# A change to a kernel

A Trainium2 kernel in Tile. Each change is traced through the code before it is run; then its result is given, and at the end why.

## The inputs

From the reference program:

~~~python
kernel_name = 'mk_gnn_resnorm_d2_gnn_r8_989f23'
~~~

The reference program's inputs, by name, type and shape:

~~~text
x: float32 [12500, 64]
src: int32 [400000]
dst: int32 [400000]
edge_attr_64: float32 [400000, 64]
L0_gnn_W1_l: float32 [64, 64]
L0_gnn_b1_l: float32 [64]
L0_gnn_W1_r: float32 [64, 64]
L0_gnn_W2_l: float32 [64, 64]
L0_gnn_b2_l: float32 [64]
L0_gnn_W2_r: float32 [64, 64]
L1_gnn_Wq: float32 [64, 64]
L1_gnn_bq: float32 [64]
L1_gnn_Wk: float32 [64, 64]
L1_gnn_bk: float32 [64]
L1_gnn_We: float32 [64, 64]
L1_gnn_be: float32 [64]
L1_gnn_Wv: float32 [64, 64]
L1_gnn_bv: float32 [64]
~~~

## The kernel

This version passes the check below. Parts that the changes do not touch are left out, as marked.

~~~python
from contextlib import ExitStack
import numpy as np
import concourse.bass as bass
import concourse.tile as tile
from concourse import mybir
from concourse._compat import with_exitstack
from concourse.bass import ds
from concourse.masks import make_identity
F32 = mybir.dt.float32
F16 = mybir.dt.float16
BF16 = mybir.dt.bfloat16
I32 = mybir.dt.int32
AF = mybir.ActivationFunctionType
ALU = mybir.AluOpType
AX = mybir.AxisListType
ET = mybir.EngineType
PSUM = bass.MemoryType.PSUM
DRAM = bass.MemoryType.DRAM
P = 128
D = 64
H = 4
DH = D // H
TPG = 25
WIN = 256
WIN_LOG2 = 8
NBB = 7
EPS = 1e-5
N_NODES = 12500
# ... lines 29 to 39 stand in the diff
SPAN = ((0.87, 8.0), (0.94, 8.0))
TT = 5
GW = 52
MARGIN = 1600
BACK = 256
def edges_before(d):
    return N_EDGES * (min(d, N_NODES) / N_NODES) ** 0.5
def windows_of(block):
    best, cut = [0.0] + [1e30] * P, [None] * (P + 1)
    for a in range(P):
        for n in range(1, min(DMAX, P - a) + 1):
            m = edges_before(block * P + a + n) - edges_before(block * P + a)
            t = int(-(-(m + 5 * m ** 0.5 + 2) // P))
            cost = t * (263 + 25.5 * n)
            if (block == 0 or t <= 2) and best[a] + cost < best[a + n]:
                best[a + n], cut[a + n] = best[a] + cost, (a, n, t)
    found, a = [], P
    while a:
        found.append(cut[a])
        a = cut[a][0]
    return found[::-1]
class Plan:
    def __init__(self, b0, b1):
        self.blocks, pieces = [], []
        for b in range(b0, b1):
            of_block = []
            for a, n, t in windows_of(b):
                of_block.append((a, n, len(pieces), t))
                pieces += [(b * P + a, j) for j in range(t)]
            self.blocks.append(of_block)
        self.batches = []
        for q in range(0, len(pieces), P):
            part = pieces[q:q + P]
            lo = max(0, int(edges_before(part[0][0]) // P) - 16)
            hi = min(NT, int(edges_before(part[-1][0]) // P) + 17)
            self.batches.append((lo, hi - lo, any(j for _, j in part)))
        pieces += [(N_NODES, 0)] * (-len(pieces) % P)
        self.table = np.array([[d, d * NB, 0, j, j + 1] for d, j in pieces], np.float32)
        self.table = self.table.reshape(-1, P, PLAN).transpose(1, 0, 2)
PLANS = Plan(0, B1), Plan(B1, B2)
PLAN_TABLE = np.ascontiguousarray(np.concatenate([p.table for p in PLANS], axis=1))
def first_group(block):
    return int((edges_before(block * P) - MARGIN) // (TT * P))
@with_exitstack
def tile_gnn(ctx: ExitStack, tc, x, src, dst, edge, W1l, b1l, W1r, W2l, b2l, W2r,
             Wq, bq, Wk, bk, We, be, Wv, bv, plan, out):
    nc = tc.nc
    N, E = N_NODES, N_EDGES
    assert x.shape[0] == N and src.shape[0] == E
    TS = sum(CUT)
    ES = TS * P
    assert E == SG * ES
    NP = NB * P
    TMAX = max(CUT)
    groups = []
    for g in range(SG):
        for j in range(2):
            t0 = 0 if j == 0 else CUT[0]
            w = int(SPAN[j][0] * (g + 1) + SPAN[j][1]) + 1
            groups.append((2 * g + j, g * ES + t0 * P, g * TS + t0, CUT[j], min(P, w + w % 2)))
    G0 = first_group(B1)
    NG = NT // TT - G0
    BASE = B1 * P - BACK
    NACC = NP - BASE + GW
    dram = ctx.enter_context(tc.tile_pool(name="dram", bufs=1, space=DRAM))
# ... lines 105 to 109 left out
    t1_tab = dram.tile([NP, 3 * F1], BF16, name="t1_tab")
    t2_tab = dram.tile([NP, 3 * F1], BF16, name="t2_tab")
    e_tab = dram.tile([ROWS, 2, P], F32, name="e_tab")
    f_tab = dram.tile([NT], F32, name="f_tab")
    f2_tab = dram.tile([2 * SG], F32, name="f2_tab")
    f5_tab = dram.tile([NT // TT], F32, name="f5_tab")
    a_tabs = [dram.tile([P, NB * P], BF16, name=f"a_tab{b}") for b in range(B1)]
    fast = ctx.enter_context(ExitStack())
    const = fast.enter_context(tc.tile_pool(name="const", bufs=1))
    def rows(table, b, nb):
        return table[b * P:(b + nb) * P, :].rearrange("(b p) d -> p b d", p=P)
    ident = const.tile([P, P], F32, name="ident")
    make_identity(nc, ident)
    iota = const.tile([P, P], F32, name="iota")
    nc.gpsimd.iota(iota, pattern=[[1, P]], base=0, channel_multiplier=0, allow_small_or_imprecise_dtypes=True)
    part = const.tile([P, 1], F32, name="part")
    nc.gpsimd.iota(part, pattern=[[0, 1]], base=0, channel_multiplier=1, allow_small_or_imprecise_dtypes=True)
# ... lines 127 to 148 left out
    with tc.tile_pool(name="prep", bufs=1) as prep, \
            tc.tile_pool(name="prep_ps", bufs=1, space=PSUM) as pps:
# ... lines 151 to 159 left out
        nc.sync.dma_start(f_tab.rearrange("(g t) -> g t", t=TS), firsts)
        f5 = prep.tile([SG, TS // TT], F32, name="f5")
        nc.vector.tensor_copy(f5, firsts.rearrange("g (a t) -> g a t", t=TT)[:, :, 0])
        nc.sync.dma_start(f5_tab.rearrange("(g t) -> g t", t=TS // TT), f5)
# ... lines 164 to 167 left out
        hi_i = prep.tile([SG, ES], I32, name="hi_i")
        nc.vector.tensor_scalar(hi_i, s_a, 7, None, op0=ALU.arith_shift_right)
        e_sb = prep.tile([SG, TS, 2, P], F32, name="e_sb")
        nc.vector.scalar_tensor_tensor(
            e_sb[:, :, 0, :], d_a[:, :ES].rearrange("g (t e) -> g t e", e=P), float(NB),
            hi_i.rearrange("g (t e) -> g t e", e=P), op0=ALU.mult, op1=ALU.add)
        nc.vector.tensor_scalar(s_a, s_a, P - 1, None, op0=ALU.bitwise_and)
        nc.vector.tensor_copy(e_sb[:, :, 1, :], s_a.rearrange("g (t e) -> g t e", e=P))
        nc.sync.dma_start(e_tab[:NT].rearrange("(g t) k e -> g t k e", t=TS), e_sb)
        none = prep.tile([ROWS - NT, 2, P], F32, name="none")
        nc.vector.memset(none, float(NB * NP))
        nc.sync.dma_start(e_tab[NT:], none)
        ws = prep.tile([D, 8, D], F32, name="ws")
        for i, w in enumerate((W1l, W1r, W2l, W2r, Wk, Wv, Wq, We)):
# ... lines 182 to 189 left out
        nc.vector.tensor_tensor(be_f, be_f, be_b[:, 0, :], ALU.subtract)
        nc.vector.tensor_copy(be_b[:, 1, :], be_f)
        nc.vector.tensor_tensor(be_b[:, 2, :], be_f, be_b[:, 1, :], ALU.subtract)
# ... lines 193 to 195 left out
        nc.vector.tensor_copy(be8, be_3.rearrange("k (o d) -> k o d", o=1).to_broadcast([3, 8, D]))
        wt = pps.tile([D, 8, D], F32, name="wt")
        for i in range(8):
            nc.tensor.transpose(wt[:, i, :], ws[:, i, :], ident[:D, :D])
        for i, to in enumerate((w1[:D, :D], w1[:D, D:], w2[:D, :D], w2[:D, D:], wkvq[:D, 0:D],
                                wkvq[:D, D:2 * D], wkvq[:D, 2 * D:], we2[:D, :D])):
            nc.vector.tensor_copy(to, wt[:, i, :])
# ... lines 203 to 206 left out
        for j, a, b in ((0, 0, CUT[0] * P - 1), (1, CUT[0] * P, ES - 1)):
            nc.vector.tensor_sub(span[:, 0:1], d_a[:, b:b + 1], d_a[:, a:a + 1])
            nc.vector.tensor_scalar(span[:, 1:2], part[:SG, :], SPAN[j][0], SPAN[j][0] + SPAN[j][1],
                                    op0=ALU.mult, op1=ALU.add)
            nc.vector.tensor_tensor(bad[:SG, 1 + j:2 + j], span[:, 0:1], span[:, 1:2], ALU.is_gt)
        for col, block in ((3, B1), (4, B2)):
            e = first_group(block) * TT * P - 1
            at = d_a[e // ES:e // ES + 1, e % ES:e % ES + 1]
            edge_d = prep.tile([1, 1], I32, name=f"edge_d{block}")
            nc.sync.dma_start(edge_d, dst[e:e + 1].rearrange("(o e) -> o e", o=1))
            nc.vector.tensor_scalar(bad[0:1, col:col + 1], edge_d, float(block * P), None, op0=ALU.is_ge)
    nc.sync.dma_start(startb, f2_tab.rearrange("(o n) -> o n", o=1).to_broadcast([P, 2 * SG]))
    nc.vector.tensor_copy(start_i, startb[0:1, :, :])
    def gather_rows(to, table, idx):
        nc.gpsimd.indirect_dma_start(out=to, out_offset=None, in_=table,
                                     in_offset=bass.IndirectOffsetOnAxis(ap=idx, axis=0))
    def layer_norm(work, y, nb, to, most):
        def per_row(a):
            return a[:, :nb].rearrange("p (b o) -> p b o", o=1).to_broadcast([P, nb, D])
        m = work.tile([P, most], F32, name="ln_m")
# ... lines 227 to 253 stand in the diff
    ps = sage.enter_context(tc.tile_pool(name="ps", bufs=1, space=PSUM))
    def with_ones(tile):
        nc.gpsimd.memset(tile[:, :, D:D + 1], 1.0)
        for i in (1, 2):
            nc.gpsimd.memset(tile[:, :, i * F1 + D:i * F1 + F1], 0.0)
        return tile
    feats = with_ones(big.tile([P, NB, 3 * F1], BF16, name="feats"))
    outgoing = [with_ones(big.tile([P, 4, 3 * F1], BF16, name=f"outgoing{i}")) for i in range(2)]
    iota16 = big.tile([P, NB * DMAX], F16, name="iota16")
    nc.gpsimd.iota(iota16, pattern=[[1, NB * DMAX]], base=0, channel_multiplier=0,
                   allow_small_or_imprecise_dtypes=True)
    plan_sb = big.tile([P, PLAN_TABLE.shape[1], PLAN], F32, name="plan_sb")
    nc.sync.dma_start(plan_sb, plan)
    acc = big.tile([F1, NACC], F32, name="acc")
    s_t = big.tile([P, NG, TT], I32, name="s_t")
    d_t = big.tile([P, NG, TT], F16, name="d_t")
    start5 = big.tile([P, NG], F32, name="start5")
    at5 = big.tile([1, NG], I32, name="at5")
    nc.sync.dma_start(start5, f5_tab[G0:].rearrange("(o n) -> o n", o=1).to_broadcast([P, NG]))
    at5_f = big.tile([1, NG], F32, name="at5_f")
    nc.vector.tensor_scalar(at5_f, start5[0:1, :], float(BASE), 0.0, op0=ALU.subtract, op1=ALU.max)
    nc.vector.tensor_copy(at5, at5_f)
    nc.vector.tensor_scalar(at5_f, start5[0:1, :], float(BASE), None, op0=ALU.is_lt)
# ... lines 277 to 341 stand in the diff
                            ALU.is_equal)
                        build.low = low
                    hot = work.tile([P, NB * DMAX], BF16, name="hot", bufs=6)[:, :NB * n]
# ... lines 345 to 427 stand in the diff
    def to_columns(a, nb):
# ... lines 429 to 439 stand in the diff
        for i in range(nb):
            nc.tensor.matmul(both[:, i, :], columns[:, i * P:(i + 1) * P], w, start=True, stop=True)
        return both
    def by_part(a):
        return a.rearrange("p b (k d) -> p b k d", k=3)[:, :, :, :D]
    def load_x(to, b, nb):
        full = min(nb, N // P - b)
        if full:
            nc.sync.dma_start(to[:, :full, :], rows(x, b, full))
        if full < nb:
            nc.vector.memset(to[:, full, :], 0.0)
            nc.sync.dma_start(to[:N % P, full, :], x[N - N % P:, :])
# ... lines 452 to 466 stand in the diff
        nc.sync.dma_start(r, r1_tab[:, b:b + nb, :])
        nc.vector.tensor_copy(cnt[:, b:b + nb], sums[:, :, D])
        nc.vector.tensor_scalar(rec[:, b:b + nb], cnt[:, b:b + nb], 1.0, None, op0=ALU.max)
        nc.vector.reciprocal(rec[:, b:b + nb], rec[:, b:b + nb])
# ... lines 471 to 487 stand in the diff
        nc.sync.dma_start(r, r2_tab[:, b:b + nb, :])
        x_b = work.tile([P, 4, D], F32, name="x_b")[:, :nb, :]
        load_x(x_b, b, nb)
        y = work.tile([P, 4, D], F32, name="h")[:, :nb, :]
        nc.vector.tensor_copy(raw[:, b:b + nb], sums[:, :, D])
# ... lines 493 to 503 stand in the diff
        for i in range(0, nb, 2):
            n = min(2, nb - i)
# ... lines 506 to 644 stand in the diff
    big = fast.enter_context(tc.tile_pool(name="attn_big", bufs=1))
    acc = big.tile([D, NP + P], F32, name="acc_a")
    startp = big.tile([P, SG, 2], F32, name="startp")
    nc.vector.tensor_scalar(startp, startb, part, None, op0=ALU.add)
    s_i = big.tile([P, SG, TS], I32, name="s_i")
    drel = big.tile([P, SG, TS], F32, name="drel")
    with tc.tile_pool(name="ends", bufs=2) as ends_pool:
        step = 25
        for g in range(0, SG, step):
            d_i = ends_pool.tile([P, step, TS], I32, name="d_i")
            for ends, to in ((src, s_i[:, g:g + step, :]), (dst, d_i)):
                v = ends.rearrange("(g e) -> g e", e=ES)[g:g + step, :]
                for j, a in ((0, 0), (1, CUT[0])):
                    nc.sync.dma_start(to[:, :, a:a + CUT[j]],
                                      v[:, a * P:(a + CUT[j]) * P].rearrange("g (p t) -> p g t", p=P))
            for j, a in ((0, 0), (1, CUT[0])):
                nc.vector.tensor_tensor(drel[:, g:g + step, a:a + CUT[j]], d_i[:, :, a:a + CUT[j]],
                                        startb[:, g:g + step, j:j + 1].to_broadcast([P, step, CUT[j]]), ALU.subtract)
    nc.vector.memset(acc[:, :NP // 2], 0.0)
    nc.gpsimd.memset(acc[:, NP // 2:], 0.0)
    def one_hot(pool, group):
# ... lines 666 to 668 left out
        nc.vector.tensor_tensor(hot, iota[:, :W].rearrange("p (o w) -> p o w", o=1).to_broadcast([P, T, W]),
                                d.to_broadcast([P, T, W]), ALU.is_equal)
        return hot
    def start_of(group, engine):
        i = group[0]
        return nc.values_load(start_i.rearrange("o g j -> o (g j)")[0:1, i:i + 1], engines=[engine],
                              min_val=0, max_val=N - 1,
                              skip_runtime_bounds_check_because="a destination is one of the N nodes")
    def window_sums(ps, group, msg, hot):
        i, e0, c, T, W = group
        sums = ps.tile([D, P], F32, name="sums", bufs=2)[:, :W]
        for t in range(T):
            nc.tensor.matmul(sums, msg[:, t, :], hot[:, t, :], start=(t == 0), stop=(t == T - 1))
        into = acc[:, ds(start_of(group, ET.DVE), W)]
        nc.vector.tensor_tensor(into, into, sums, ALU.add)
    def attend(work, ps, group, got):
# ... lines 685 to 687 left out
        for a in range(0, T, 8):
            n = min(8, T - a)
            turned = ps.tile([P, 4, P], F32, name="turned", bufs=2)
            eaT = work.tile([P, 4, P], F32, name="eaT", bufs=2)
            ee = ps.tile([P, 8, D], F32, name="ee", bufs=2)
            qe = ps.tile([P, 8, D], F32, name="qe", bufs=2)
            pairs = [(j, min(2, n - j)) for j in range(0, n, 2)]
            for j, m in pairs:
                nc.tensor.transpose(turned[:m * D, j // 2, :],
                                    ea[:, a + j:a + j + m, :].rearrange("p t d -> p (t d)"), ident)
# ... lines 698 to 701 left out
            whole = n // 2
            if whole:
                nc.scalar.copy(eaT[:, :whole, :], turned[:, :whole, :])
            if n % 2:
                nc.scalar.copy(eaT[:D, whole, :], turned[:D, whole, :])
# ... lines 707 to 713 left out
        nc.vector.tensor_reduce(score, prod[:, :T, :].rearrange("p t (h d) -> p (t h) d", h=H), AX.X, ALU.add)
        nc.vector.tensor_scalar(score, score, -5.0, 5.0, op0=ALU.max, op1=ALU.min)
        nc.scalar.activation(score, score, AF.Exp)
        msg = work.tile([P, TMAX, D], F32, name="msg", bufs=2)
        nc.vector.tensor_tensor(
            msg[:, :T, :].rearrange("p t (h d) -> p t h d", h=H),
            kv[:, :T, D:].rearrange("p t (h d) -> p t h d", h=H),
            score.rearrange("p (t h o) -> p t h o", h=H, o=1).to_broadcast([P, T, H, DH]), ALU.mult)
        return msg
    with tc.tile_pool(name="attn_work", bufs=3) as work, \
            tc.tile_pool(name="attn_ps", bufs=1, space=PSUM) as ps:
        before = None
        for group in groups:
            i, e0, c, T, W = group
            kv = work.tile([P, TMAX, 2 * D], F32, name="kv", bufs=4)
            for t in range(T):
                gather_rows(kv[:, t, :], kv_tab, s_i.rearrange("p g t -> p (g t)")[:, c + t:c + t + 1])
            ea = work.tile([P, TMAX, D], F32, name="ea")
            nc.sync.dma_start(ea[:, :T, :], edge[e0:e0 + T * P, :].rearrange("(p t) d -> p t d", p=P))
            d_row = work.tile([P, TMAX * P], I32, name="d_row", bufs=2)[:W, :T * P]
            nc.sync.dma_start(d_row, dst[e0:e0 + T * P].rearrange("(o e) -> o e", o=1).to_broadcast([W, T * P]))
            qw = work.tile([P, 3 * D], BF16, name="qw")[:W, :]
            nc.sync.dma_start(qw, q_tab[ds(start_of(group, ET.SP), W), :])
            hotT = work.tile([P, TMAX * P], BF16, name="hotT", bufs=2)[:W, :T * P]
            nc.vector.tensor_scalar(hotT, d_row, startp.rearrange("p g j -> p (g j)")[:W, i:i + 1], None,
                                    op0=ALU.is_equal)
            hot = one_hot(work, group)
            got = kv, ea, hotT.rearrange("w (p t) -> w p t", t=T), qw
            msg = attend(work, ps, group, got)
            if before:
                window_sums(ps, *before)
            before = group, msg, hot
        window_sums(ps, *before)
    with tc.tile_pool(name="u3", bufs=3) as work, tc.tile_pool(name="u3_ps", bufs=2, space=PSUM) as ps:
        for b in range(0, NB, 7):
            nb = min(7, NB - b)
            back = ps.tile([P, 8, D], F32, name="back")
            for i in range(nb):
                nc.tensor.transpose(back[:, i, :], acc[:, (b + i) * P:(b + i + 1) * P], ident[:D, :D])
            y = work.tile([P, 8, D], F32, name="y")[:, :nb, :]
# ... lines 754 to 761 stand in the diff
            if full < nb:
                nc.sync.dma_start(out[N - N % P:, :], o[:N % P, full, :])
        one = work.tile([P, 1], F32, name="one")
        nc.vector.tensor_reduce(one, bad, AX.X, ALU.max)
        turned = ps.tile([1, P], F32, name="turned_bad", bufs=1)
        nc.tensor.transpose(turned, one, ident)
        bad_f = work.tile([1, 1], F32, name="bad_f")
        nc.vector.tensor_reduce(bad_f, turned, AX.X, ALU.max)
        nc.vector.tensor_copy(bad_i, bad_f)
    unfit = nc.values_load(bad_i[0:1, 0:1], min_val=0, max_val=1,
                           skip_runtime_bounds_check_because="the result of comparisons")
    fast.close()
    with tc.If(unfit > 0):
        general_gnn(tc, x, src, dst, edge, W1l, b1l, W1r, W2l, b2l, W2r, Wq, bq, Wk, bk, We, be, Wv, bv, out)
@with_exitstack
def general_gnn(ctx: ExitStack, tc, x, src, dst, edge, W1l, b1l, W1r, W2l, b2l, W2r,
             Wq, bq, Wk, bk, We, be, Wv, bv, out):
    nc = tc.nc
    N = x.shape[0]
    E = src.shape[0]
    NG = E // (P * TPG)
    assert E == NG * P * TPG and NG <= P
    NB = -(-N // P)
    NP = NB * P
    NACC = NP + WIN
    batches = [(b, min(NBB, NB - b)) for b in range(0, NB, NBB)]
    src_g = src.rearrange("(g p t) -> g p t", p=P, t=TPG)
    dst_g = dst.rearrange("(g p t) -> g p t", p=P, t=TPG)
    edge_g = edge.rearrange("(g p t) d -> g p t d", p=P, t=TPG)
    const = ctx.enter_context(tc.tile_pool(name="g_const", bufs=1))
    big = ctx.enter_context(tc.tile_pool(name="g_big", bufs=1))
    dram = ctx.enter_context(tc.tile_pool(name="g_dram", bufs=1, space=DRAM))
# ... lines 794 to 796 left out
    def rows(table, b, nb):
        return table[b * P:(b + nb) * P, :].rearrange("(b p) d -> p b d", p=P)
    ident = const.tile([P, P], F32, name="ident")
    make_identity(nc, ident)
    iota_i = const.tile([P, WIN], I32, name="iota_i")
    nc.gpsimd.iota(iota_i, pattern=[[1, WIN]], base=0, channel_multiplier=0)
    iota = const.tile([P, WIN], F32, name="iota")
    nc.vector.tensor_copy(iota, iota_i)
# ... lines 805 to 818 left out
    startb = const.tile([P, NG], F32, name="startb")
    start_i = const.tile([1, NG], I32, name="start_i")
    more_i = const.tile([1, NG], I32, name="more_i")
    any_i = const.tile([1, 1], I32, name="any_i")
    rec = const.tile([P, NB], F32, name="rec")
    acc = big.tile([D + 1, NACC], F32, name="acc")
    x_sb = big.tile([P, NB, D], F32, name="x_sb")
    with tc.tile_pool(name="g_prep", bufs=1) as prep, \
            tc.tile_pool(name="g_prep_ps", bufs=1, space=PSUM) as pps:
        d_i = prep.tile([P, NG, TPG], I32, name="d_i")
# ... lines 829 to 840 left out
        for i, to in enumerate((w1l[:D, :D], w1r[:D, :], w2l, w2r[:D, :], wkvq[:D, 0:D],
                                wkvq[:D, D:2 * D], wkvq[:D, 2 * D:], we2[:D, :D])):
# ... lines 843 to 846 left out
        lo = prep.tile([P, NG], F32, name="lo")
# ... lines 848 to 850 left out
        ends = []
        for part, op in ((lo, ALU.min), (hi, ALU.max)):
            turned = pps.tile([NG, P], F32, name=f"turned_{op.name}")
            nc.tensor.transpose(turned, part, ident)
            col = prep.tile([NG, 1], F32, name=f"col_{op.name}")
# ... lines 856 to 871 left out
    def window_sums(pools, msg, width, dst_rel, start):
        work, ps = pools
        sums = ps.tile([D + 1, WIN], F32, name="sums", bufs=2)
# ... lines 875 to 887 left out
    def edge_sums(name, width, load, gather, messages, work_bufs):
        nc.vector.memset(acc[:, :NACC // 2], 0.0)
        nc.gpsimd.memset(acc[:, NACC // 2:], 0.0)
        with tc.tile_pool(name=f"g_{name}_work", bufs=work_bufs) as work, \
                tc.tile_pool(name=f"g_{name}_ps", bufs=1, space=PSUM) as ps, \
                tc.tile_pool(name=f"g_{name}_pipe", bufs=1) as pipe_pool:
            pools = work, ps
            def compute(pipe, g, got):
                msg, dst_rel = messages(pools, got)
# ... lines 897 to 901 left out
        left = nc.values_load(any_i[0:1, 0:1], min_val=0, max_val=N,
                              skip_runtime_bounds_check_because="a difference of two nodes, shifted")
        with tc.If(left > 0):
            with tc.tile_pool(name=f"g_{name}_more", bufs=1) as work, \
                    tc.tile_pool(name=f"g_{name}_more_ps", bufs=1, space=PSUM) as ps:
                pools = work, ps
                with tc.For_i(0, NG, 1) as g:
                    got = gather(work.tile, g, load(work.tile, g))
                    msg, dst_rel = messages(pools, got)
                    more = nc.values_load(more_i[0:1, ds(g, 1)], min_val=0, max_val=N // WIN,
                                          skip_runtime_bounds_check_because="nodes of a group over WIN")
                    start = start_of(g, [ET.DVE])
                    with tc.For_i(0, more, 1) as w:
                        nc.vector.tensor_scalar(dst_rel, dst_rel, float(WIN), None, op0=ALU.subtract)
                        at = nc.s_assert_within(start + (w + 1) * WIN, 0, N - 1, skip_runtime_bounds_check_because=(
                            "the group's last window starts at or before its greatest destination"))
                        window_sums(pools, msg, width, dst_rel, at)
    def gather_rows(to, table, idx, t):
        nc.gpsimd.indirect_dma_start(
            out=to, out_offset=None, in_=table,
            in_offset=bass.IndirectOffsetOnAxis(ap=idx[:, t:t + 1], axis=0))
# ... lines 923 to 928 left out
    def sage_sums(name, table, counted):
        def gather(make, g, got):
            si, di = got
            msg = make([P, TPG, D + 1], F32, name="msg")
# ... lines 933 to 938 left out
    def to_rows(tr, fT, b, nb, a):
        turned = tr.tile([D, NBB * P], F32, name="turned")
# ... lines 941 to 943 left out
    def layer_norm(work, y, nb, to):
        def per_row(a):
            return a[:, :nb].rearrange("p (b o) -> p b o", o=1).to_broadcast([P, nb, D])
        m = work.tile([P, NBB], F32, name="ln_m")
        nc.vector.tensor_reduce(m[:, :nb], y, AX.X, ALU.add)
        nc.vector.tensor_scalar(m[:, :nb], m[:, :nb], 1.0 / D, None, op0=ALU.mult)
        nc.vector.tensor_tensor(y, y, per_row(m), ALU.subtract)
        sq = work.tile([P, NBB, D], F32, name="ln_sq")
        nc.scalar.activation(sq[:, :nb, :], y, AF.Square)
        v = work.tile([P, NBB], F32, name="ln_v")
        nc.vector.tensor_reduce(v[:, :nb], sq[:, :nb, :], AX.X, ALU.add)
        nc.scalar.activation(v[:, :nb], v[:, :nb], AF.Sqrt, bias=eps, scale=1.0 / D)
        nc.vector.reciprocal(v[:, :nb], v[:, :nb])
        nc.vector.tensor_tensor(to, y, per_row(v), ALU.mult)
    with tc.tile_pool(name="g_feat", bufs=1) as feat:
        fT = feat.tile([D + 1, NP], F32, name="fT")
        nc.vector.memset(fT[D:D + 1, :], 1.0)
        with tc.tile_pool(name="g_x_ps", bufs=2, space=PSUM) as tr:
# ... lines 962 to 970 left out
        with tc.tile_pool(name="g_u1", bufs=3) as work, \
                tc.tile_pool(name="g_u1_ps", bufs=2, space=PSUM) as ps:
            for b, nb in batches:
                left = ps.tile([P, NBB, D + 1], F32, name="left")
# ... lines 975 to 990 left out
        with tc.tile_pool(name="g_u2", bufs=2) as work, \
                tc.tile_pool(name="g_u2_ps", bufs=1, space=PSUM) as ps:
            for b, nb in batches:
                left = ps.tile([P, NBB, D], F32, name="left")
# ... lines 995 to 999 left out
                x_b = x_sb[:, b:b + nb, :]
# ... lines 1001 to 1030 left out
    def attend(pools, got):
        work, ps = pools
# ... lines 1033 to 1035 left out
        for c in range(0, TPG, 8):
            n = min(8, TPG - c)
            turned = ps.tile([P, 4, P], F32, name="turned", bufs=2)
# ... lines 1039 to 1054 left out
        msg = work.tile([P, TPG, D], F32, name="msg", bufs=1)
# ... lines 1056 to 1061 left out
    with tc.tile_pool(name="g_u3", bufs=3) as work, tc.tile_pool(name="g_u3_ps", bufs=2, space=PSUM) as ps:
        for b, nb in batches:
# ... lines 1064 to 1078 left out
def kernel(**inputs):
# ... lines 1080 to 1086 left out
    for name in _INS:
        a = _np.ascontiguousarray(inputs[name])
        arrays[f"in_{name}_dram"] = a
        args.append(nc.dram_tensor(f"in_{name}_dram", a.shape, _mybir.dt.from_np(a.dtype), kind="ExternalInput").ap())
    arrays["plan_dram"] = PLAN_TABLE
    args.append(nc.dram_tensor("plan_dram", PLAN_TABLE.shape, _mybir.dt.from_np(PLAN_TABLE.dtype), kind="ExternalInput").ap())
# ... lines 1093 to 1097 left out
~~~

## The check

Each version is built for the chip and then run in the instruction-level simulator with its race detector on. The run must end, and the outputs must be finite and agree with the reference within bounds. A version can fail by a data race, a semaphore race, a deadlock, NaN or inf, wrong values, a read of memory that it has not written, or a refusal by the build. The simulator fills memory that was never written with NaN and refuses most reads of bytes that still belong to an earlier tile. Tile gives a tile its slot at its first write; tiles of one tag take their slots in the order in which the code first writes them, while other ready work may be reordered; a deadlock over slots is found when the kernel is built.

## Change 1, to the kernel above

~~~diff
--- before.py
+++ after.py
@@ -29,11 +29,12 @@
 N_EDGES = 400000
 NB = -(-N_NODES // P)
 NT = N_EDGES // P
-B1 = 40
+B1 = 44
 B2 = 68
 DMAX = 5
 F1 = D + 1
 ROWS = NT + 40
+QUARTERS = [(s, min(25, NB - s)) for s in range(0, NB, 25)]
 PLAN = 5
 SG = 125
 CUT = (12, 13)
@@ -227,27 +228,24 @@
         nc.vector.tensor_reduce(m[:, :nb], y, AX.X, ALU.add)
         nc.vector.tensor_scalar(m[:, :nb], m[:, :nb], 1.0 / D, None, op0=ALU.mult)
         nc.vector.tensor_tensor(y, y, per_row(m), ALU.subtract)
-        yield
-        sq = work.tile([P, most, D], F32, name="ln_sq")
+        sq = work.tile([P, most, D], F32, name="ln_sq", bufs=1)
         nc.scalar.activation(sq[:, :nb, :], y, AF.Square)
-        yield
         v = work.tile([P, most], F32, name="ln_v")
         nc.vector.tensor_reduce(v[:, :nb], sq[:, :nb, :], AX.X, ALU.add)
-        yield
         nc.scalar.activation(v[:, :nb], v[:, :nb], AF.Sqrt, bias=eps, scale=1.0 / D)
-        yield
         nc.vector.reciprocal(v[:, :nb], v[:, :nb])
         nc.vector.tensor_tensor(to, y, per_row(v), ALU.mult)
     def per_node(r, b, nb):
         return r[:, b:b + nb].rearrange("p (b o) -> p b o", o=1).to_broadcast([P, nb, D])
-    class Tasks:
-        def add(self, task):
-            for _ in task:
-                pass
-        def tick(self):
-            pass
-        def drain(self):
-            pass
+    def together(*streams):
+        going = [[gen, total, until, 0.0] for gen, total, until in streams]
+        while going:
+            first = min(going, key=lambda g: g[3] / g[1] * g[2])
+            cost = next(first[0], None)
+            if cost is None:
+                going.remove(first)
+            else:
+                first[3] += cost
     sage = fast.enter_context(ExitStack())
     big = sage.enter_context(tc.tile_pool(name="big", bufs=1))
     work = sage.enter_context(tc.tile_pool(name="work", bufs=2))
@@ -277,65 +275,52 @@
     nc.vector.tensor_reduce(bad[0:1, 5:6], at5_f, AX.X, ALU.max)
     def misc():
         return ps.tile([P, 512], F32, name="misc", bufs=2)
-    def pieces_of(pl, b, k, columns):
+    def pieces_of(pl, b, k):
         lo, n, more = pl.batches[b]
-        first = work.tile([P, 160], F32, name="first")[:, :n]
-        nc.sync.dma_start(first, f_tab[lo:lo + n].rearrange("(o n) -> o n", o=1).to_broadcast([P, n]))
-        yield
-        junk = work.tile([P, 160], F32, name="junk")
+        first = work.tile([P, 160], F32, name="first")
+        nc.sync.dma_start(first[:, :n], f_tab[lo:lo + n].rearrange("(o n) -> o n", o=1).to_broadcast([P, n]))
         count = work.tile([P, 1], F32, name="count")
-        nc.vector.tensor_scalar(junk[:, :n], first, plan_sb[:, k, 0:1], None, op0=ALU.is_lt, op1=ALU.add,
+        nc.vector.tensor_scalar(first[:, :n], first[:, :n], plan_sb[:, k, 0:1], None, op0=ALU.is_lt, op1=ALU.add,
                                 accum_out=count)
         nc.vector.tensor_scalar(count, count, float(lo - 1), 0.0, op0=ALU.add, op1=ALU.max)
         idx = work.tile([P, 3], I32, name="idx")
         nc.vector.tensor_scalar(idx, plan_sb[:, k, 2:5], count, None, op0=ALU.add)
-        yield
-        tables = [work.tile([P, 2, P], F32, name=f"rows{i}") for i in range(3)]
-        for i in range(3):
-            if i or more:
-                gather_rows(tables[i].rearrange("p k e -> p (k e)"), e_tab.rearrange("t k e -> t (k e)"),
-                            idx[:, i:i + 1])
-        for _ in range(12):
-            yield
+        tables = [work.tile([P, 2, P], F32, name=f"rows{i}", bufs=1 if i == 0 else 2) for i in range(not more, 3)]
+        for i, table in enumerate(tables):
+            i += not more
+            gather_rows(table.rearrange("p k e -> p (k e)"), e_tab.rearrange("t k e -> t (k e)"), idx[:, i:i + 1])
         at = work.tile([P, 1], F32, name="at")
-        nc.vector.tensor_scalar(junk[:, :P], tables[0 if more else 1][:, 0, :], plan_sb[:, k, 1:2], None,
+        nc.vector.tensor_scalar(first[:, :P], tables[0][:, 0, :], plan_sb[:, k, 1:2], None,
                                 op0=ALU.is_lt, op1=ALU.add, accum_out=at)
-        past = work.tile([P, 1, P], I32, name="past")
-        nc.vector.tensor_scalar(past[:, 0, :], iota, at, None, op0=ALU.is_lt)
+        past = work.tile([P, P], I32, name="past")
+        nc.vector.tensor_scalar(past, iota, at, None, op0=ALU.is_lt)
         for i in range(2):
-            nc.vector.copy_predicated(tables[1][:, i, :], past[:, 0, :], tables[2][:, i, :])
-        nc.vector.tensor_scalar(tables[1][:, 0, :], tables[1][:, 0, :], plan_sb[:, k, 1:2], None, op0=ALU.subtract)
-        yield
+            nc.vector.copy_predicated(tables[-2][:, i, :], past, tables[-1][:, i, :])
+        nc.vector.tensor_scalar(tables[-2][:, 0, :], tables[-2][:, 0, :], plan_sb[:, k, 1:2], None, op0=ALU.subtract)
         turned = misc()[:, :2 * P].rearrange("p (k e) -> p k e", k=2)
         for i in range(2):
-            nc.tensor.transpose(turned[:, i, :], tables[1][:, i, :], ident)
-        yield
+            nc.tensor.transpose(turned[:, i, :], tables[-2][:, i, :], ident)
         to = work.tile([P, 2, P], F32, name="columns", bufs=3)
         nc.scalar.copy(to, turned)
-        columns[b] = to
-    def build(pl, k0, tasks, each):
-        columns = {}
-        coming = []
-        def prepare(b):
-            if b < len(pl.batches):
-                task = pieces_of(pl, b, k0 + b, columns)
-                coming.append(b)
-                tasks.add(task)
-        prepare(0)
-        prepare(1)
+        return to
+    def cost_of(window):
+        return window[3] * (263 + 25.5 * window[1])
+    def build(pl, b0, k0, keep, products):
+        columns = [pieces_of(pl, 0, k0), pieces_of(pl, 1, k0 + 1)]
+        before = None
         for b, of_block in enumerate(pl.blocks):
             A = work.tile([P, NB, P], BF16, name="A", bufs=2)
-            for a, n, q0, t in of_block:
+            whole, done = sum(map(cost_of, of_block)), 0.0
+            for window in of_block:
+                a, n, q0, t = window
                 win = ps.tile([P, 512], F32, name="win", bufs=3)[:, :NB * n]
                 for j in range(t):
                     batch, col = divmod(q0 + j, P)
-                    if col == 0:
-                        prepare(batch + 2)
-                    while batch not in columns:
-                        tasks.tick()
+                    if col == 0 and batch + 2 < len(pl.batches):
+                        columns.append(pieces_of(pl, batch + 2, k0 + batch + 2))
                     of = columns[batch]
                     if col % 8 == 0:
-                        low = work.tile([P, 8, P], BF16, name="low", bufs=3)
+                        low = work.tile([P, 8, P], BF16, name="low")
                         nc.vector.tensor_tensor(
                             low, iota.rearrange("p (o l) -> p o l", o=1).to_broadcast([P, 8, P]),
                             of[:, 1, col:col + 8].rearrange("p (c o) -> p c o", o=1).to_broadcast([P, 8, P]),
@@ -345,83 +330,65 @@
                     nc.vector.tensor_scalar(hot, iota16[:, :NB * n], of[:, 0, col:col + 1], None, op0=ALU.is_equal)
                     nc.tensor.matmul(win, build.low[:, col % 8, :], hot, start=(j == 0), stop=(j == t - 1))
                 nc.scalar.copy(A[:, :, a:a + n], win.rearrange("p (d b) -> p b d", b=NB))
-                yield
-            each(b, A)
-    def times_A(A, agg, ready):
-        for b in range(NB):
-            nc.tensor.matmul(agg, A[:, b, :], feats[:, b, :], start=(b == 0), stop=(b == NB - 1))
-            if b % 4 == 3:
-                yield
-        ready()
+                done += cost_of(window)
+                if before:
+                    before(done / whole)
+                yield cost_of(window)
+            keep(b, A)
+            before = products.begin(b0 + b, A)
+        before(1.0)
     def edges_of(g, n):
-        for ends, name in ((src, "s"), (dst, "d")):
-            by_tile = work.tile([P, P], I32, name=f"{name}_tile")[:n * TT, :]
+        for ends in (src, dst):
+            by_tile = work.tile([P, P], I32, name="by_tile", bufs=1)[:n * TT, :]
             a = (G0 + g) * TT
             nc.sync.dma_start(by_tile, ends.rearrange("(t e) -> t e", e=P)[a:a + n * TT, :])
-            yield
-            by_f = work.tile([P, P], F32, name=f"{name}_tile_f")[:n * TT, :]
+            by_f = work.tile([P, P], F32, name="by_f", bufs=1)[:n * TT, :]
             nc.scalar.copy(by_f, by_tile)
-            yield
             turned = misc()[:, :n * TT]
             nc.tensor.transpose(turned, by_f, ident[:n * TT, :n * TT])
-            yield
             turned = turned.rearrange("p (g t) -> p g t", t=TT)
-            if name == "s":
-                nc.vector.tensor_copy(s_t[:, g:g + n, :], turned)
+            if ends is src:
+                nc.scalar.copy(s_t[:, g:g + n, :], turned)
             else:
                 nc.vector.tensor_tensor(
                     d_t[:, g:g + n, :], turned,
                     start5[:, g:g + n].rearrange("p (g o) -> p g o", o=1).to_broadcast([P, n, TT]), ALU.subtract)
-            yield
-    def fetch(g, table):
-        msg = work.tile([P, TT, 3 * F1], BF16, name="msg", bufs=6)
+    def sum_up(g, table):
+        msg = work.tile([P, TT, 3 * F1], BF16, name="msg", bufs=5)
         for t in range(TT):
             gather_rows(msg[:, t, :], table, s_t[:, g, t:t + 1])
-        return msg
-    def sum_up(g, msg):
         hot = work.tile([P, TT, GW], BF16, name="t_hot")
         nc.vector.tensor_tensor(hot, iota[:, :GW].rearrange("p (o w) -> p o w", o=1).to_broadcast([P, TT, GW]),
                                 d_t[:, g, :].rearrange("p (t o) -> p t o", o=1).to_broadcast([P, TT, GW]), ALU.is_equal)
-        yield
         sums = ps.tile([P, GW], F32, name="sums")[:F1, :]
         for t in range(TT):
             for i in range(3):
                 nc.tensor.matmul(sums, msg[:, t, i * F1:(i + 1) * F1], hot[:, t, :],
                                  start=(t + i == 0), stop=(t == TT - 1 and i == 2))
-        yield
         at = nc.values_load(at5[0:1, g:g + 1], engines=[ET.DVE], min_val=0, max_val=NP - BASE,
                             skip_runtime_bounds_check_because="a node, from BASE")
         into = acc[:, ds(at, GW)]
         nc.vector.tensor_tensor(into, into, sums, ALU.add)
-    def gathered(block, table, finish, tasks):
+    def gathered(block, table, then, prepare):
         nc.vector.memset(acc[:, :NACC // 2], 0.0)
         nc.gpsimd.memset(acc[:, NACC // 2:], 0.0)
         todo = [(b, min(4, NB - b)) for b in range(block, NB, 4)]
-        ahead = []
         for g in range(first_group(block) - G0, NG):
-            ahead.append((g, fetch(g, table)))
-            yield
-            if len(ahead) > 4:
-                yield from sum_up(*ahead.pop(0))
-                done = (ahead[0][0] + G0) * TT * P - MARGIN
-                while todo and edges_before((todo[0][0] + todo[0][1]) * P) < min(done, N_EDGES - MARGIN):
-                    tasks.add(finish(*todo.pop(0)))
-        while ahead:
-            yield
-            yield from sum_up(*ahead.pop(0))
-        for b in todo:
-            tasks.add(finish(*b))
+            if prepare and g % 25 == 0:
+                edges_of(g, min(25, NG - g))
+            sum_up(g, table)
+            yield 1
+            done = (g + 1 + G0) * TT * P - MARGIN
+            while todo and (g == NG - 1 or edges_before((todo[0][0] + todo[0][1]) * P) < min(done, N_EDGES - MARGIN)):
+                of_gathered(*todo.pop(0), then)
     def parts(y, to):
         nb = y.shape[1]
-        left = work.tile([P, 4, D], F32, name="left")[:, :nb, :]
+        left = work.tile([P, 4, D], F32, name="left", bufs=1)[:, :nb, :]
         nc.scalar.copy(to[:, :, 0, :], y)
-        yield
         nc.vector.tensor_tensor(left, y, to[:, :, 0, :], ALU.subtract)
-        yield
         nc.scalar.copy(to[:, :, 1, :], left)
-        yield
         nc.vector.tensor_tensor(to[:, :, 2, :], left, to[:, :, 1, :], ALU.subtract)
-    turned_rows = [big.tile([D + 1, 4 * P], F32, name=f"turned{i}") for i in range(3)]
+    turned_rows = [big.tile([D + 1, 4 * P], F32, name=f"turned{i}") for i in range(2)]
     for t in turned_rows:
         nc.vector.memset(t[D:D + 1, :], 1.0)
     turn = [0]
@@ -429,11 +396,9 @@
         turned = misc()[:D, :]
         for i in range(nb):
             nc.tensor.transpose(turned[:, i * P:(i + 1) * P], a[:, i, :], ident)
-        yield
-        to = turned_rows[turn[0] % 3]
+        to = turned_rows[turn[0] % 2]
         turn[0] += 1
         nc.scalar.copy(to[:D, :nb * P], turned[:, :nb * P])
-        yield
         return to
     def left_right(columns, w, nb):
         both = misc().rearrange("p (b d) -> p b d", d=2 * D)[:, :nb, :]
@@ -452,15 +417,13 @@
     def first_features(b, nb):
         x_b = work.tile([P, 4, D], F32, name="x_b")[:, :nb, :]
         load_x(x_b, b, nb)
-        yield
-        columns = yield from to_columns(x_b, nb)
+        columns = to_columns(x_b, nb)
         both = left_right(columns, w1, nb)
-        yield
-        r = work.tile([P, 4, D], F32, name="r_out")[:, :nb, :]
+        r = work.tile([P, 4, D], F32, name="r_out", bufs=1)[:, :nb, :]
         nc.scalar.copy(r, both[:, :, D:])
         nc.sync.dma_start(r1_tab[:, b:b + nb, :], r)
         to = feats[:, b:b + nb, :]
-        yield from parts(both[:, :, :D], by_part(to))
+        parts(both[:, :, :D], by_part(to))
         nc.sync.dma_start(rows(t1_tab, b, nb), to)
     def first_layer(b, nb, sums):
         r = work.tile([P, 4, D], F32, name="r_in")[:, :nb, :]
@@ -471,17 +434,14 @@
         h = work.tile([P, 4, D], F32, name="h")[:, :nb, :]
         nc.vector.tensor_tensor(h, sums[:, :, :D], per_node(rec, b, nb), ALU.mult)
         nc.vector.tensor_tensor(h, h, r, ALU.add)
-        yield
         nc.scalar.activation(h, h, AF.Relu)
-        yield
-        columns = yield from to_columns(h, nb)
+        columns = to_columns(h, nb)
         both = left_right(columns, w2, nb)
-        yield
-        r = work.tile([P, 4, D], F32, name="r_out")[:, :nb, :]
+        r = work.tile([P, 4, D], F32, name="r_out", bufs=1)[:, :nb, :]
         nc.scalar.copy(r, both[:, :, D:])
         nc.sync.dma_start(r2_tab[:, b:b + nb, :], r)
         to = outgoing[turn[0] % 2][:, :nb, :]
-        yield from parts(both[:, :, :D], by_part(to))
+        parts(both[:, :, :D], by_part(to))
         nc.sync.dma_start(rows(t2_tab, b, nb), to)
     def second_layer(b, nb, sums):
         r = work.tile([P, 4, D], F32, name="r_in")[:, :nb, :]
@@ -493,11 +453,10 @@
         nc.vector.tensor_tensor(y, sums[:, :, :D], per_node(rec, b, nb), ALU.mult)
         nc.vector.tensor_tensor(y, y, r, ALU.add)
         nc.vector.tensor_tensor(y, y, x_b, ALU.add)
-        o = work.tile([P, 4, D], F32, name="o")[:, :nb, :]
-        yield from layer_norm(work, y, nb, o, 4)
+        o = work.tile([P, 4, D], F32, name="o", bufs=1)[:, :nb, :]
+        layer_norm(work, y, nb, o, 4)
         nc.sync.dma_start(x1_tab[:, b:b + nb, :], o)
-        yield
-        columns = yield from to_columns(o, nb)
+        columns = to_columns(o, nb)
         kv = work.tile([P, 4, 2 * D], F32, name="kv", bufs=1)[:, :nb, :]
         q = work.tile([P, 4, D], F32, name="q", bufs=1)[:, :nb, :]
         qp = work.tile([P, 4, 3, D], BF16, name="qp", bufs=1)[:, :nb, :, :]
@@ -506,139 +465,81 @@
             kvq = misc()[:, :6 * D].rearrange("p (b d) -> p b d", d=3 * D)
             for j in range(n):
                 nc.tensor.matmul(kvq[:, j, :], columns[:, (i + j) * P:(i + j + 1) * P], wkvq, start=True, stop=True)
-            yield
             nc.vector.tensor_copy(kv[:, i:i + n, :], kvq[:, :n, :2 * D])
             nc.scalar.mul(q[:, i:i + n, :], kvq[:, :n, 2 * D:], DH ** -0.5)
-            yield
         nc.sync.dma_start(rows(kv_tab, b, nb), kv)
-        yield from parts(q, qp)
+        parts(q, qp)
         nc.sync.dma_start(rows(q_tab, b, nb), qp.rearrange("p b k d -> p b (k d)"))
     def of_gathered(b, nb, then):
         sums = misc()[:, :4 * F1].rearrange("p (b d) -> p b d", d=F1)[:, :nb, :]
         for i in range(nb):
             a = (b + i) * P - BASE
             nc.tensor.transpose(sums[:, i, :], acc[:, a:a + P], ident[:F1, :F1])
-        yield
-        yield from then(b, nb, sums)
+        then(b, nb, sums)
     class Products:
-        def __init__(self, tasks, then):
-            self.tasks, self.then = tasks, then
-            self.waiting, self.done, self.aggs, self.sums = [], 0, {}, {}
-        def steps(self):
-            while True:
-                while not self.waiting:
-                    yield
-                b, A = self.waiting.pop(0)
-                if b // 2 not in self.aggs:
-                    self.aggs[b // 2] = ps.tile([P, 2, 3 * F1], F32, name="agg", bufs=2), []
-                agg, there = self.aggs[b // 2]
-                for s in range(NB):
-                    nc.tensor.matmul(agg[:, b % 2, :], A[:, s, :], feats[:, s, :], start=(s == 0), stop=(s == NB - 1))
-                    if s % 4 == 3:
-                        yield
-                there.append(b)
-                if len(there) == 2:
-                    self.tasks.add(self.collect(b - b % 2, agg))
-                self.done += 1
+        def __init__(self, then):
+            self.then, self.aggs, self.sums = then, {}, {}
+        def begin(self, b, A, s0=0):
+            if b // 2 not in self.aggs:
+                self.aggs[b // 2] = ps.tile([P, 2, 3 * F1], F32, name="agg", bufs=2), []
+            agg, there = self.aggs[b // 2]
+            done = [0]
+            def up_to(part):
+                while done[0] < part * A.shape[1]:
+                    s = s0 + done[0]
+                    nc.tensor.matmul(agg[:, b % 2, :], A[:, done[0], :], feats[:, s, :],
+                                     start=(s == 0), stop=(s == NB - 1))
+                    done[0] += 1
+                    if s == NB - 1:
+                        there.append(b)
+                        if len(there) == 2:
+                            self.collect(b - b % 2, agg)
+            return up_to
         def collect(self, b, agg):
-            yield
             if b // 4 not in self.sums:
-                self.sums[b // 4] = work.tile([P, 4, F1], F32, name="sums4"), []
+                self.sums[b // 4] = work.tile([P, 4, F1], F32, name="sums4", bufs=1), []
             sums, there = self.sums[b // 4]
             nc.vector.tensor_reduce(sums[:, b % 4:b % 4 + 2, :], agg.rearrange("p b (k d) -> p b d k", k=3),
                                     AX.X, ALU.add)
             there.append(b)
             if len(there) == 2:
-                yield
-                yield from self.then(b - b % 4, 4, sums)
-    tasks = Tasks()
-    for b in range(0, NB, 4):
-        tasks.add(first_features(b, min(4, NB - b)))
-    for g in range(0, NG, 25):
-        for _ in edges_of(g, min(25, NG - g)):
-            tasks.tick()
-    products = Products(tasks, first_layer)
+                self.then(b - b % 4, 4, sums)
+    def again(products):
+        for b in range(B1):
+            for s, n in QUARTERS:
+                A = work.tile([P, QUARTERS[0][1], P], BF16, name="A2", bufs=3)[:, :n, :]
+                nc.sync.dma_start(A, a_tabs[b].rearrange("p (s d) -> p s d", d=P)[:, s:s + n, :])
+                products.begin(b, A, s)(1.0)
+                yield 1
+    def first_features_all():
+        for b in range(0, NB, 4):
+            first_features(b, min(4, NB - b))
+            yield 1
     def keep(b, A):
         if b == 0:
             nc.vector.tensor_reduce(bad[:, 6:7], A.rearrange("p b d -> p (b d)"), AX.X, ALU.max)
             nc.vector.tensor_scalar(bad[:, 6:7], bad[:, 6:7], 255.5, None, op0=ALU.is_gt)
         nc.sync.dma_start(a_tabs[b], A.rearrange("p b d -> p (b d)"))
-        products.waiting.append((b, A))
-    n_windows = sum(len(b) for b in PLANS[0].blocks)
-    tail_steps = (NT // TT - first_group(B1)) * 3
-    side = gathered(B1, t1_tab, lambda b, nb: of_gathered(b, nb, first_layer), tasks)
-    mul = products.steps()
-    main = build(PLANS[0], 0, tasks, keep)
-    rate_tail, rate_mul = tail_steps / n_windows, 1.15 * B1 * 25 / n_windows
-    owed_t = owed_m = 0.0
-    for _ in main:
-        tasks.tick()
-        owed_t += rate_tail
-        owed_m = owed_m + rate_mul if products.waiting or products.done or owed_m else 0.0
-        while owed_t >= 1:
-            owed_t -= 1
-            next(side, None)
-        while owed_m >= 1:
-            owed_m -= 1
-            next(mul)
-    while products.done < B1:
-        next(mul)
-        tasks.tick()
-    for _ in side:
-        tasks.tick()
-    tasks.drain()
+    def whole_cost(pl):
+        return sum(cost_of(w) for b in pl.blocks for w in b)
+    first_block = sum(map(cost_of, PLANS[0].blocks[0])) / whole_cost(PLANS[0])
+    together((build(PLANS[0], 0, 0, keep, Products(first_layer)), whole_cost(PLANS[0]), 1.0),
+             (first_features_all(), -(-NB // 4), 0.9 * first_block),
+             (gathered(B1, t1_tab, first_layer, True), NG, 1.0))
     total = work.tile([P, 1], F32, name="total")
     nc.vector.tensor_reduce(total, cnt, AX.X, ALU.add)
     all_ps = misc()[0:1, 0:1]
     nc.tensor.matmul(all_ps, total, ones_col, start=True, stop=True)
     nc.vector.tensor_scalar(bad[0:1, 7:8], all_ps, float(E), None, op0=ALU.not_equal)
-    zero = work.tile([P, 3 * D], BF16, name="zero")
+    zero = work.tile([P, 3 * D], BF16, name="zero", bufs=1)
     nc.vector.memset(zero, 0.0)
     nc.sync.dma_start(q_tab[NP:, :], zero)
     for b in range(0, NB, 14):
         nc.sync.dma_start(feats[:, b:b + 14, :], rows(t2_tab, b, 14))
-    products = Products(tasks, second_layer)
-    again = list(range(B1))
-    new = PLANS[1]
-    side = gathered(B2, t2_tab, lambda b, nb: of_gathered(b, nb, second_layer), tasks)
-    mul = products.steps()
-    n_windows = sum(len(b) for b in new.blocks)
-    tail_steps = (NT // TT - first_group(B2)) * 3
-    rate_tail, rate_mul = tail_steps / n_windows, 1.05 * B2 * 25 / n_windows
-    def load_again():
-        b = again.pop(0)
-        A = work.tile([P, NB, P], BF16, name="A", bufs=2)
-        nc.sync.dma_start(A.rearrange("p b d -> p (b d)"), a_tabs[b])
-        products.waiting.append((b, A))
-    def keep_new(b, A):
-        products.waiting.append((B1 + b, A))
-    owed_t = owed_m = 0.0
-    main = build(new, len(PLANS[0].batches), tasks, keep_new)
-    while again:
-        load_again()
-        while products.waiting:
-            next(mul)
-            owed_t += rate_tail * n_windows / (B2 * 25)
-            while owed_t >= 1:
-                owed_t -= 1
-                next(side, None)
-            tasks.tick()
-    for _ in main:
-        tasks.tick()
-        owed_t += rate_tail * (1 - B1 / B2)
-        owed_m = owed_m + 1.15 * (B2 - B1) * 25 / n_windows if products.done < B2 else 0.0
-        while owed_t >= 1:
-            owed_t -= 1
-            next(side, None)
-        while owed_m >= 1:
-            owed_m -= 1
-            next(mul)
-    while products.done < B2:
-        next(mul)
-        tasks.tick()
-    for _ in side:
-        tasks.tick()
-    tasks.drain()
+    products = Products(second_layer)
+    together((build(PLANS[1], B1, len(PLANS[0].batches), lambda b, A: None, products), whole_cost(PLANS[1]), 1.0),
+             (again(products), B1 * len(QUARTERS), 1.0),
+             (gathered(B2, t2_tab, second_layer, False), NT // TT - first_group(B2), 1.0))
     nc.vector.tensor_tensor(raw, raw, cnt, ALU.not_equal)
     nc.vector.tensor_reduce(bad[:, 8:9], raw, AX.X, ALU.max)
     sage.close()
@@ -754,8 +655,7 @@
             nc.sync.dma_start(y, x1_tab[:, b:b + nb, :])
             nc.vector.tensor_tensor(y, y, back[:, :nb, :], ALU.add)
             o = work.tile([P, 8, D], F32, name="o")
-            for _ in layer_norm(work, y, nb, o[:, :nb, :], 8):
-                pass
+            layer_norm(work, y, nb, o[:, :nb, :], 8)
             full = min(nb, N // P - b)
             if full:
                 nc.sync.dma_start(rows(out, b, full), o[:, :full, :])
~~~

### Trace

1. The hunks in order.
- Constants: `B1` 40→44, new `QUARTERS` = (0,25),(25,25),(50,25),(75,23), as NB = 98.
- `layer_norm`: yields removed, `ln_sq` bufs=1.
- `Tasks` is replaced by `together`, which interleaves generators by weighted progress.
- `pieces_of`: plain function; `junk` folded into `first`, `rows0` bufs=1, skipped if not `more`.
- `build`: drives products through `before`; `low` drops to the pool's 2.
- `edges_of`, `sum_up`: called inline in `gathered`; tags `by_tile`, `by_f` bufs=1, `msg` bufs=5.
- `parts`, `to_columns`, layer functions: yields removed; `left`, `r_out`, `o` bufs=1, `turned_rows` 3→2.
- `Products`: `begin`/`up_to`/`collect`; `sums4` bufs=1.
- `again` with tag `A2` bufs=3; two `together` calls replace the drive loops.
- Final `layer_norm` call made plain.

2. `layer_norm` has no yield left, so the plain call runs it. Its two printed callers, `second_layer` and the last phase, are both plain calls. Closed.

3. `pieces_of`: with `more` the list is rows0, rows1, rows2, and `tables[-2]`, `tables[-1]` are rows1, rows2. Without it the list is rows1, rows2, the added `i += not more` gathers with idx columns 1 and 2, and `tables[0]` is rows1, as before. `first[:, :P]` is used as an output; `first` is 160 wide, and the unwritten tail is not read. The in-place `first[:, :n]` has identical input and output patterns, not a partial overlap. Closed.

4. `columns` bufs=3: at `col == 0` of batch b, batch b+2 is made while b and b+1 live. Three are needed and the older one has had its last read. `low` with 2 is used by at most the current and the previous group of eight. Closed.

5. `up_to(part)`: `done` and `whole` add the same costs in the same order, so the last window gives exactly 1.0 and all 98 matmuls of the previous A are issued. `A` bufs=2 holds the current and previous blocks. For `A2`, `s = s0 + done[0]` runs 0..24, then to 97; start at s=0, stop at s=97. One agg is 2*195*4 = 1560 bytes, inside one 2 KiB bank. Within an agg the two blocks run one after the other; the Trainium skill's PSUM page says a first matmul clears bits and not data, so the finished half survives. Closed.

6. Space: `A2` adds 3*25*128*2 = 19200 bytes. Reductions: `msg` 1950, `low` 2048, `turned` 2048, tile tags 3072, `acc` 2048, `junk` 1280, `rows0`, `left`, `r_out`, `o`, `ln_sq` 1024 each (5120), `sums4` 1040, and some smaller. That comes to about 19 KiB. Near balance; the total cannot be formed from the printed lines. No finding.

7. First `together`: all keys start at 0, so build runs one window, then `first_features_all` one step, then `gathered` one. Does the gather have its table? The first group executes `gather_rows(msg[:, t, :], table, s_t[:, g, t:t + 1])` on `t1_tab` when the code has written only `rows(t1_tab, 0, 4)`. Features advance by 0.9*first_block/25 in key and gathered by 1/208, so with first_block around 0.1 some twenty groups are coded before the features end. Dependencies follow code order, so the gather is not made to wait for rows written later. Unless every source lies in the first 512 nodes, unwritten rows come in. The sources' distribution is not printed, but nothing restricts it. This is a simulation-time fault: a read of unwritten DRAM, with NaN.

8. `feats` for the first products: the features end at 0.9 of block 0's cost and `begin` comes after block 0, so code order is right there. Closed.

9. Second `together`: `build` (blocks 44..67) and `again` (blocks 0..43) share one `products`. Are two open aggs enough? Each stream holds one incomplete pair, and the tag has two slots. For `sums4`, each stream also holds one incomplete set of four, and the tag has one slot. In which order do they open and close?

10. Timing. Around block 44 there are about 24 edges per node; n=3 gives m≈71, 71+42+2 < 128, so t=1 and cost 339.5. A block is about 42 of these plus a remainder, near 14.6k. From about block 64 n=4 fits and a block costs about 11.7k. The total is about 338k. One build block therefore matches about 1.9 `again` blocks.

11. Block 45's products finish one block late, so `collect(44)` comes at the end of block 46, at 3 blocks of progress. `collect(46)` comes at 5 blocks. In `again` blocks these are about 5.7 and 9.5. The `again` stream opens `sums4` at 2, 6, 10 and closes at 4, 8, 12. So the order is: again open 2, close 4; build open 5.7; again open 6, again close 8; build close 9.5. The second `again` set is nested inside build's set.

12. The slot consequences. Build's `sums4` has its slot from 5.7 until its last reader, `nc.vector.tensor_tensor(y, sums[:, :, :D], per_node(rec, b, nb), ALU.mult)` in `second_layer(44, ...)`. Again's `sums4` (blocks 4..7) is written next and waits for that release. At 8 the code calls `second_layer(4, ...)`, whose `y` of tag `h` reads the waiting `sums4`. At 9.5 comes the `y` of block 44, also tag `h`.

13. Can reordering escape? Tiles of one tag are first written in code order, so block 44's `y` follows block 4's `y`. Block 4's `y` needs again's `sums4`; that needs build's `sums4` released; that needs block 44's `y`. The cycle is closed with no matmul order involved.

14. How sensitive is it? The nested case needs an `again` open in the first 1.8 of the 3.8-block interval. The first instance has a margin of about 0.3 blocks, and later intervals shift the phase by less than the window's width, so some interval hits even if step 10 is slightly off.

15. `together` does not depend on slots, so nothing there throttles the second opener. Phase one has a single `Products` user, so `sums4` is safe there.

16. Ranking: the `sums4` cycle is found when the kernel is built, before simulation. The early gather of `t1_tab` would appear only in the run. Forecast: the build reports a slot deadlock on `sums4`; failing that, unwritten `t1_tab` rows.

Verdict before the run: it deadlocks (chance of passing: 4 in 100).

### Result

The version deadlocked.

~~~text
DeadlockException: Deadlock detected!
Tile r_in_34176 (needed by I-34177, InstDMACopy from kernel.py::448) is waiting for a slot of tag 'r_in' (without tag= or offset=, a tile's tag is its name) of pool 'work' (bufs=2); all of that tag's slots are held by r_in_33372, r_in_33743.
Tile x_b_34178 (needed by I-34179, InstDMACopy from kernel.py::413) is waiting for a slot of tag 'x_b' (without tag= or offset=, a tile's tag is its name) of pool 'work' (bufs=2); all of that tag's slots are held by x_b_33374, x_b_33745.
Tile rows1_39500 (needed by I-39504, InstDMACopy from kernel.py::222) is waiting for a slot of tag 'rows1' (without tag= or offset=, a tile's tag is its name) of pool 'work' (bufs=2); all of that tag's slots are held by rows1_34910, rows1_37204.
Tile sums4_32641 (needed by I-32642, InstTensorReduce from kernel.py::502) is waiting for a slot of tag 'sums4' (without tag= or offset=, a tile's tag is its name) of pool 'work' (bufs=1); all of that tag's slots are held by sums4_32603.
Tile agg_32714 (needed by I-32715, InstMatmult from kernel.py::490) is waiting for a slot of tag 'agg' (without tag= or offset=, a tile's tag is its name) of pool 'ps' (bufs=2); all of that tag's slots are held by agg_31144, agg_32681.
Tile A2_32998 (needed by I-32999, InstDMACopy from kernel.py::511) is waiting for a slot of tag 'A2' (without tag= or offset=, a tile's tag is its name) of pool 'work' (bufs=3); all of that tag's slots are held by A2_32712, A2_32824, A2_32888.
Tile msg_34750 (needed by I-34753, InstDMACopy from kernel.py::222) is waiting for a slot of tag 'msg' (without tag= or offset=, a tile's tag is its name) of pool 'work' (bufs=5); all of that tag's slots are held by msg_33949, msg_34108, msg_34299, msg_34460, msg_34617.
Tile sums_33967 (needed by I-33968, InstMatmult from kernel.py::366) is waiting for a slot of tag 'sums' (without tag= or offset=, a tile's tag is its name) of pool 'ps' (bufs=1); all of that tag's slots are held by sums_33809.
[cut]
~~~

## Trying a fix

Steps 11 to 13 found it: waiting `sums4_32641` belongs to `again`, and `sums4_32603`, the only slot at bufs=1, to `build`. Two streams need two slots; `first` and `past` can give the bytes. Step 7's early gather needs the features coded first.

~~~diff
--- before.py
+++ after.py
@@ -278,5 +278,5 @@
     def pieces_of(pl, b, k):
         lo, n, more = pl.batches[b]
-        first = work.tile([P, 160], F32, name="first")
+        first = work.tile([P, 160], F32, name="first", bufs=1)
         nc.sync.dma_start(first[:, :n], f_tab[lo:lo + n].rearrange("(o n) -> o n", o=1).to_broadcast([P, n]))
         count = work.tile([P, 1], F32, name="count")
@@ -293,5 +293,5 @@
         nc.vector.tensor_scalar(first[:, :P], tables[0][:, 0, :], plan_sb[:, k, 1:2], None,
                                 op0=ALU.is_lt, op1=ALU.add, accum_out=at)
-        past = work.tile([P, P], I32, name="past")
+        past = work.tile([P, P], I32, name="past", bufs=1)
         nc.vector.tensor_scalar(past, iota, at, None, op0=ALU.is_lt)
         for i in range(2):
@@ -498,5 +498,5 @@
         def collect(self, b, agg):
             if b // 4 not in self.sums:
-                self.sums[b // 4] = work.tile([P, 4, F1], F32, name="sums4", bufs=1), []
+                self.sums[b // 4] = work.tile([P, 4, F1], F32, name="sums4", bufs=2), []
             sums, there = self.sums[b // 4]
             nc.vector.tensor_reduce(sums[:, b % 4:b % 4 + 2, :], agg.rearrange("p b (k d) -> p b d k", k=3),
@@ -521,4 +521,7 @@
             nc.vector.tensor_scalar(bad[:, 6:7], bad[:, 6:7], 255.5, None, op0=ALU.is_gt)
         nc.sync.dma_start(a_tabs[b], A.rearrange("p b d -> p (b d)"))
+    def later(lead, stream):
+        yield lead
+        yield from stream
     def whole_cost(pl):
         return sum(cost_of(w) for b in pl.blocks for w in b)
@@ -526,5 +529,6 @@
     together((build(PLANS[0], 0, 0, keep, Products(first_layer)), whole_cost(PLANS[0]), 1.0),
              (first_features_all(), -(-NB // 4), 0.9 * first_block),
-             (gathered(B1, t1_tab, first_layer, True), NG, 1.0))
+             (later(first_block * NG / (1 - first_block), gathered(B1, t1_tab, first_layer, True)),
+              NG / (1 - first_block), 1.0))
     total = work.tile([P, 1], F32, name="total")
     nc.vector.tensor_reduce(total, cnt, AX.X, ALU.add)
~~~

Each stream keeps at most one `sums4` open, so two slots cover every overlap; `agg` already has two. The added 1040 bytes are met by 640 from `first` and 512 from `past`, both used only inside one `pieces_of` call. The lead puts `gathered` at key `first_block`, past the last feature step at 0.864 of it, so `t1_tab` is whole. A further fault hidden behind the deadlock remains possible; a pass is the likelier outcome. Chance of passing: 82 in 100.

The patched version passed the check.

The run confirms that two `sums4` slots clear the deadlock, a cure; the patched version was not run on a chip. "waiting `sums4_32641` belongs to `again`" is likely wrong: it is `build`'s, and "Steps 11 to 13 found it" holds only for the overlap. The delayed `gathered` and the two `bufs=1` cuts were not tested alone. The delay gives up overlap with block 0, and the cuts give up overlap between `pieces_of` calls.

## Why change 1 failed

`again` runs the step that opens its second set at key 23/176, or 5.75 of its blocks. `build` runs the window that opens its first at about 5.8: three blocks of about 14.57k out of 329.5k, less a window. So `again` likely has the slot and `build`'s reduce waits.

That reduce keeps `build`'s finished `agg` held. `build` then opens its next `agg`, whose reduce targets the same waiting tile. `again` needs a third `agg` to finish its own set and free the slot, and both are taken. That closes the cycle.

The rule comes from the message: a tile waits until a slot of its tag is free. Before the change, one `steps` loop served blocks in turn, over the pool's two `sums4` slots.

A read follows only writes coded before it. Before the change, `first_features` was coded in full before `gathered` ran; no run showed the early gather as a failure.

On a chip. The build stops while the instructions are being ordered, so no program exists and nothing reaches a chip.

The trace in hindsight. Step 9 decided it with its two streams and one `sums4` slot, and the overlap of sets in step 11 holds. Steps 10 to 14 each hold something false.

Step 10: "from about block 64 n=4 fits"; m must be at most 81, reached from block 61, so the total is about 329.5k, not "338k".

Step 11: "build open 5.7; again open 6"; recounted, `again` opens just before `build`, so the sets overlap and neither is nested.

Step 12: "Build's `sums4` has its slot"; likely `again`'s has it.

Step 13's `h` cycle assumed that order; the likely cycle runs through `agg`, which step 9 asked about and never followed.

Step 14: "The first instance has a margin of about 0.3 blocks"; recounted, `again` opens about 0.05 of a block ahead of `build`, so the first instance is not the nested case.

Step 6 rested on left-out lines. Step 7's early `t1_tab` gather was not reached by the failing run.

To carry over. When two interleaved streams share an accumulating tile's tag, count the sets open at once against `bufs`, comparing each generator's progress before the step that opens a set, and follow which PSUM slots a stalled reduce keeps held.
